# A change to a kernel

A Trainium2 kernel in raw Bass. Each change is traced through the code before it is run; then its result is given, and at the end why.

## The inputs

The reference program's inputs, by name, type and shape:

~~~text
x: float32 [2, 1024, 256]
ctx_768: float32 [2, 77, 192]
L0_attn_W_in: float32 [2064, 256]
L0_attn_b_in: float32 [2064]
L0_attn_in_ln_w: float32 [256]
L0_attn_in_ln_b: float32 [256]
L0_attn_W_out: float32 [256, 512]
L0_attn_out_ln_w: float32 [256]
L0_attn_out_ln_b: float32 [256]
L0_attn_smear_factor: float32 [16]
L0_attn_log_scale: float32 [16]
L0_xattn_Wq: float32 [256, 1024]
L0_xattn_Wk: float32 [192, 1024]
L0_xattn_Wv: float32 [192, 1024]
L0_xattn_Wout: float32 [1024, 256]
L0_xattn_bout: float32 [256]
L0_ffn_gate_w: bfloat16 [32, 256]
L0_ffn_bias: float32 [32]
L0_ffn_W1: bfloat16 [32, 256, 128]
L0_ffn_W3: bfloat16 [32, 256, 128]
L0_ffn_W2: bfloat16 [32, 128, 256]
L0_ffn_sw1: bfloat16 [128, 256]
L0_ffn_sw3: bfloat16 [128, 256]
L0_ffn_sw2: bfloat16 [256, 128]
L1_attn_Wq: float32 [256, 1024]
L1_attn_Wk: float32 [256, 256]
L1_attn_Wv: float32 [256, 256]
L1_attn_Wo: float32 [1024, 256]
L1_xattn_Wq: float32 [256, 256]
L1_xattn_bq: float32 [256]
L1_xattn_Wkv: float32 [512, 192]
L1_xattn_bkv: float32 [512]
L1_xattn_Wo: float32 [256, 256]
L1_xattn_bo: float32 [256]
L1_ffn_Ws1: float32 [256, 128]
L1_ffn_Ws2: float32 [128, 256]
L1_ffn_W1: float32 [8, 256, 128]
L1_ffn_W2: float32 [8, 128, 256]
L1_ffn_Wr: float32 [256, 8]
L2_attn_Wq: float32 [256, 256]
L2_attn_Wk: float32 [256, 256]
L2_attn_Wv: float32 [256, 256]
L2_attn_Wo: float32 [256, 256]
L2_xattn_Wq: float32 [256, 256]
L2_xattn_Wk: float32 [256, 192]
L2_xattn_Wv: float32 [256, 192]
L2_xattn_Wo: float32 [256, 256]
L2_xattn_bo: float32 [256]
L2_ffn_prototypes: float32 [32, 256]
L2_ffn_B: float32 [32, 16, 256]
L2_ffn_A: float32 [32, 256, 16]
L2_ffn_bias: float32 [32, 256]
L2_ffn_temp: float32 []
L3_attn_W_dq: float32 [128, 256]
L3_attn_W_uq: float32 [256, 128]
L3_attn_W_dkv: float32 [128, 256]
L3_attn_W_uk: float32 [256, 128]
L3_attn_W_uv: float32 [256, 128]
L3_attn_W_o: float32 [256, 256]
L3_xattn_g_x: float32 [256]
L3_xattn_b_x: float32 [256]
L3_xattn_g_c: float32 [192]
L3_xattn_b_c: float32 [192]
L3_xattn_Wq: float32 [256, 1024]
L3_xattn_Wk: float32 [192, 1024]
L3_xattn_Wv: float32 [192, 1024]
L3_xattn_Wo: float32 [1024, 256]
L3_ffn_ln_scale: float32 [256]
L3_ffn_ln_bias: float32 [256]
L3_ffn_attn_w: float32 [256, 256]
L3_ffn_attn_b: float32 [256]
L3_ffn_gate_w: float32 [8, 256]
L3_ffn_w1: float32 [8, 256, 1024]
L3_ffn_b1: float32 [8, 1024]
L3_ffn_w2: float32 [8, 1024, 256]
L3_ffn_b2: float32 [8, 256]
L3_ffn_next_w: float32 [256, 256]
L3_ffn_next_b: float32 [256]
~~~

## The kernel

This version passes the check below. Parts that the changes do not touch are left out, as marked.

~~~python
from contextlib import ExitStack, contextmanager
import concourse.bass as bass
from concourse import mybir
F32 = mybir.dt.float32
U32 = mybir.dt.uint32
BF16 = mybir.dt.bfloat16
ALU = mybir.AluOpType
ACT = mybir.ActivationFunctionType
AX = mybir.AxisListType
P = 128
D = 256
DC = D // P
B, T = 2, 1024
N = B * T
NT = N // P
TB = T // P
M = 77
CTX = 192
EPS = 1e-5
GT = 4
GN = GT * P
NG = N // GN
E0, K0 = 32, 4
# ... lines 24 to 38 left out
        self.eng, self.sem, self.n, self.turn, self.at = eng, sem, n, turn, 0
    def step(self, ins):
        ins.then_inc(self.sem, 1)
        self.at += 1
        return self.at
    def value(self, at=None):
        return self.turn * self.n + (self.at if at is None else at)
    def wait(self, at=None):
# ... lines 47 to 49 left out
class Phase:
    def __init__(self, k, name):
        self.k, self.name, self.ctx, self.sems, self.s = k, name, ExitStack(), [], {}
    def sb(self, name, shape, dt=F32):
        return self.ctx.enter_context(self.k.nc.sbuf_tensor(f"{self.name}_{name}", shape, dt))
# ... lines 55 to 58 left out
    def sems_of(self, names):
        self.s.update({n: self.sem(n) for n in names.split()})
# ... lines 61 to 70 left out
    def __init__(self, ph, x_in, bias=None, pre=None):
        self.ph, self.x_in, self.bias, self.pre = ph, x_in, bias, pre
# ... lines 73 to 90 left out
        ph = self.ph
# ... lines 92 to 95 left out
    def _norm(self, dve, ch, g, n, src, dst, done=None):
        ph = self.ph
# ... lines 98 to 118 left out
        ph = self.ph
        ch = Count(dve, ph.s["chain"], self.n_chain, g)
# ... lines 121 to 145 left out
        ph = self.ph
# ... lines 147 to 152 left out
        ph = self.ph
# ... lines 154 to 177 left out
        ch = Count(dve, ph.s["n_chain"], 0, 0)
# ... lines 179 to 226 left out
        self.tiles, self.scores, self.mask_at, self.maxima, self.exps = tiles, scores, mask_at, maxima, exps
        self.turns, self.values, self.group, self.first, self.last = turns, values, group, first, last
def causal_units(dh):
    per = min(TB, 512 // dh)
    units = []
# ... lines 232 to 241 left out
def cross_units(dh, keys, n_blocks):
    units = []
    step = P if n_blocks == 1 else 2 * P
    for u in range(NT // GT):
# ... lines 246 to 249 left out
        values = [[(n * 512 + j * P, kb[n]) for n in range(n_blocks)] for j in range(GT)]
        exps = [(j, j * step, j * step + n_blocks * M) for j in range(GT)]
# ... lines 252 to 255 left out
def attention(k, name, units, heads, dk, dh, qt, kt, v_all, o_all, kv_of=1, n_keys=N, key_rows=P):
    nc = k.nc
    cross = units[0].mask_at is None
    HB = min(2, heads)
    turns = heads // HB
    U = len(units)
# ... lines 262 to 265 left out
    before = [sum(len(u.turns) for u in units[:i]) for i in range(U + 1)]
    G = before[-1]
    OG = units[-1].group + 1
    per = units[0].per
    with Phase(k, name) as ph:
# ... lines 271 to 274 left out
        probs = ph.sb("probs", [P, 2, 1024])
        pt = ph.sb("pt", [P, 2, 1024])
        nmax = ph.sb("nmax", [P, 2, GT])
        sums = ph.sb("sums", [P, 2, per])
# ... lines 279 to 282 left out
        S = [k.ps[:, 0:2, :].rearrange("p b c -> p (b c)"), k.ps[:, 2:4, :].rearrange("p b c -> p (b c)")]
        TP = [k.ps[:, 4, :], k.ps[:, 5, :]]
        O = [k.ps[:, 6, :], k.ps[:, 7, :]]
        steps = [(p, u) for p in range(HB) for u in range(U)]
# ... lines 287 to 289 left out
        with nc.Block() as block:
# ... lines 291 to 315 left out
            def _(pe):
                pe.sem_inc(ph.s["values"], W)
                with times(pe, turns) as t:
# ... lines 319 to 335 left out
                    def turn(n):
# ... lines 337 to 340 left out
                        for a, group in enumerate(u.turns):
                            pe.wait_ge(ph.s["moved"], t * (HB * G) + g0 + a + 1)
                            for src, rows, dst in group:
                                at = dst % 512
                                ins = pe.transpose(TP[(g0 + a) % 2][0:rows, at:at + P], probs[:, n % 2, src:src + rows], k.ident[:])
                            ins.then_inc(ph.s["turned"], 1)
                    def values(n):
# ... lines 348 to 371 left out
                act.sem_inc(ph.s["exps"], 2)
# ... lines 373 to 386 left out
            def _(dve):
                dve.sem_inc(ph.s["moved"], 2)
                dve.sem_inc(ph.s["normed"], 2)
                with times(dve, turns) as t:
# ... lines 391 to 402 left out
                    def move(n):
# ... lines 404 to 407 left out
                        for a, group in enumerate(u.turns):
                            dve.wait_ge(ph.s["turned"], t * (HB * G) + g0 + a + 1)
                            rows = group[0][1]
                            lo, w = group[0][2], len(group) * P
# ... lines 412 to 435 left out
F16 = mybir.dt.float16
# ... lines 437 to 439 left out
        self.m0, self.m_row, self.m_chunk, self.q_fill = m0, m_row, m_chunk, q_fill
STACK_32 = Stack(32, [(0, 0, "h"), (0, 32, "h"), (0, 64, "l")], [(0, 0, "h"), (0, 32, "l"), (0, 64, "h")], [104], 102, 96, 102, 0)
STACK_16 = Stack(16, [(0, 0, "h"), (0, 16, "h"), (0, 32, "l"), (0, 48, "l")], [(0, 0, "h"), (0, 16, "l"), (0, 32, "h"), (0, 48, "l")],
                 [128], 126, 64, 126, 0, q_fill=0.0)
# ... lines 444 to 449 stand in the diff
        self.firsts, self.merge, self.units = firsts, merge, units
class First:
    def __init__(self, p, tile, n, step, key, w, chunk, masked):
        self.p, self.tile, self.n, self.step, self.key, self.w, self.chunk, self.masked = p, tile, n, step, key, w, chunk, masked
class Second:
    def __init__(self, key, vb, off, masked, first, last):
        self.key, self.vb, self.off, self.masked, self.first, self.last = key, vb, off, masked, first, last
class Plan:
    def __init__(self, steps, key_rows, n_keys, lead, invert_at, spread_at):
        self.steps, self.key_rows, self.n_keys = steps, key_rows, n_keys
        self.lead, self.invert_at, self.spread_at = lead, invert_at, spread_at
        self.units = [(s, u) for s, st in enumerate(steps) for u in st.units]
        self.first_unit = [sum(len(st.units) for st in steps[:s]) for s in range(len(steps) + 1)]
# ... lines 463 to 466 left out
    def lay(self, PR, C, ones):
        S = len(self.steps)
# ... lines 469 to 472 left out
        before = [add(it) for s in range(self.lead) for it in self.maxima(s)]
        for s, st in enumerate(self.steps):
            todo = self.maxima(s + self.lead) if s + self.lead < S else []
            cost = [0.15 + st.firsts[0].w / 900 if it[0] == "max" else 0.7 for it in todo]
            if s >= self.spread_at:
                at = len(todo) * 2 // 5
# ... lines 479 to 486 left out
            total, done, spent, all_cost = sum(p[2] for p in parts), 0, 0, sum(cost)
# ... lines 488 to 496 left out
def causal_plan(H, G, spread_at=2):
    gq = QC // P
    steps = []
# ... lines 500 to 507 left out
def context_plan(H, G):
    gq = QC // P
    steps = []
# ... lines 511 to 516 left out
class FirstSlot:
    def __init__(self, k, name, keep, plan, G, stack, q, kk, kv_of=1, q_pos=None, k_pos=None, side=None):
        self.plan, self.G, self.stack, self.q, self.kk, self.kv_of, self.q_pos, self.k_pos = plan, G, stack, q, kk, kv_of, q_pos, k_pos
# ... lines 520 to 525 left out
    def fill(self, pool):
        stack = self.stack
# ... lines 528 to 532 left out
        dh, G = self.stack.dh, self.G
        sp.wait_ge(self.s["filled"], 2)
        sp.sem_inc(self.s["loading"], 1)
# ... lines 536 to 541 left out
        sp.sem_inc(self.s["loading"], 1)
# ... lines 543 to 546 left out
        sp.sem_inc(self.s["loading"], 1)
# ... lines 548 to 551 left out
def packed_attention(k, name, plan, G, stack, q, kk, v_all, o_t, kv_of=1, q_pos=None, k_pos=None, gate=None, split=False, scratch=None, first=None):
    nc = k.nc
    dh = stack.dh
    MR = P // G
    own_sums = dh < MR
    C = len(stack.rows)
# ... lines 558 to 561 left out
    steps, units = plan.steps, plan.units
    S, U = len(steps), len(units)
    PR = G // 2
    GB = T // QC
    LEAD, INV, SPR = plan.lead, plan.invert_at, plan.spread_at
    pairs = not own_sums and G == 2
    SR = P // 4
    SLOTS = 5 if split else 4 if pairs else 3
    LAG = 2 if split else 0
# ... lines 571 to 577 left out
    KEEP = SPR + 1
    RAW = SPR + 2
    TBS = S // 2
    YC = G * QC // P
    n_ld = len(stack.q_parts) * GB + len(stack.k_parts) + (GB + 1 if q_pos is not None else 0)
    items, before, beside, rest = plan.lay(PR, C, not own_sums)
    turned_at = {s: a + 1 for a, (what, s, i) in enumerate(items) if what == "turn"}
    spread_of = {s: a + 1 for a, (what, s, i) in enumerate(items) if what == "spread"}
    def parts_of(s):
        return 2 if split or pairs and len(steps[s].units) % 2 == 0 and all(u.off == 0 for u in steps[s].units[0:2]) else 1
# ... lines 588 to 594 stand in the diff
        if first:
            ph.sems.extend(first.sems)
        in_scratch = FULL * G * QC
        probs = scratch[:, 0:in_scratch].rearrange("p (f g q) -> p f g q", g=G, q=QC) if split else ph.sb("probs", [P, SLOTS, G, QC])
        ph_hi, ph_lo = (ph.sb(n, [P, SLOTS, G, QC], F16) if split else None for n in ("p_hi", "p_lo"))
        v_hi, v_lo = (ph.sb(n, [P] + list(v_all.shape[1:]), F16) if split else None for n in ("v_hi", "v_lo"))
        nmax = ph.sb("nmax", [P, LEAD, 2, G, GQ])
        masked = wide_mask = None
        if in_reduce:
# ... lines 604 to 615 stand in the diff
        r_ld = [ph.sem(f"r_ld{i}") for i in range(KEEP)]
        SA = [k.ps[:, i, :] for i in range(2)]
        SB = [k.ps[0:KR, 2 + 2 * i:4 + 2 * i, :] for i in range(2)]
        X = [k.ps[:, 6, :], k.ps[:, 7, :] if own_sums else k.ps[:, 6, :]]
        Y = k.ps[:, 7, :]
        NX = 2 if own_sums else 1
        s_ = ph.s
        EV = 1 if own_sums else 2
        n_clear = 1 if own_sums else 2
        with nc.Block() as block:
            @block.sync
            def _(sp):
                def load(tb):
# ... lines 629 to 636 left out
                    sp.sem_inc(s_["loading"], 1)
# ... lines 638 to 642 left out
                    for c, r0, part in stack.k_parts:
                        rows = kk[part][hk * dh:(hk + KH) * dh].rearrange("(h d) n -> d h n", d=dh)
                        sp.dma_start(ks[slot][r0:r0 + dh, :, c, :], rows[:, :, b * plan.n_keys:(b + 1) * plan.n_keys]).then_inc(ld[slot], 16)
# ... lines 646 to 650 left out
                def maximum_rows(s):
                    st = steps[s]
                    sp.wait_ge(s_["maxed"], turned_at[s])
                    for i, m in enumerate((mh, ml)):
                        sp.dma_start(qs[(s // 2) % LOADS][R + i:R + i + 1, stack.m_chunk, st.q0 // QC, :, :], m[:, s % LEAD, :]).then_inc(m_ld[s % LEAD], 16)
# ... lines 656 to 666 stand in the diff
                    pool.memset(ks[i][stack.m0:R + 2, :, stack.m_chunk, :], 1.0).then_inc(s_["k_filled"], 1)
                pool.wait_ge(s_["k_filled"], LOADS - OWN)
                pool.memset(r_row[:], 0.0).then_inc(s_["cleared"], 1)
                if not own_sums:
                    pool.wait_ge(s_["cleared"], 1)
                    pool.memset(ones[:], 1.0).then_inc(s_["cleared"], 1)
                pool.wait_ge(s_["cleared"], n_clear)
                if split:
                    pool.wait_ge(s_["v_upper"], 1)
                    pool.tensor_tensor(v_lo[:], v_all[:], v_hi[:], ALU.subtract).then_inc(s_["v_lower"], 1)
                    for n, (s, u) in enumerate(units):
                        w = QC - u.off
# ... lines 679 to 698 stand in the diff
                        s, st = n, steps[n]
                        pool.wait_ge(s_["evac"], EV * (s + 1))
                        if own_sums:
                            pool.dma_start(y_col[:, 0, s % KEEP, :], o_raw[dh:P:MR, s % RAW, :]).then_inc(y_ld[s % KEEP], 16)
                        for half in range(0 if own_sums else parts_of(s)):
                            pool.dma_start(y_col[:, half, s % KEEP, :], sums[half * G * SR:(half + 1) * G * SR:SR, s % 2, :]).then_inc(y_ld[s % KEEP], 16)
                        if gate is not None:
                            b0 = st.batch * T + st.q0
                            raw = o_raw[:, s % RAW, :]
                            pool.tensor_tensor(raw, raw, gate[:, st.turn, b0:b0 + QC], ALU.mult).then_inc(s_["gated"], 1)
# ... lines 709 to 715 stand in the diff
                    what, s, i = items[a]
                    st = steps[s]
                    slot = (s // 2) % LOADS
                    sa = SA[a % 2]
                    if what == "max":
                        if i == 0 and s % 2 == 0:
                            if first and s == 0:
                                pe.wait_ge(first.s["loaded"], 16 * n_ld)
                            else:
                                pe.wait_ge(ld[slot], 16 * n_ld * (s // 2 // LOADS + (0 if first and slot == 0 else 1)))
                        if a >= 2:
                            pe.wait_ge(s_["maxed"], a - 1)
                        f = st.firsts[i]
                        for j in range(f.n):
                            col = j * f.step
                            q0 = (f.tile + j) * P
                            ins = pe.matmul(sa[:, col:col + f.w], qs[slot][0:stack.max_rows, 0, st.q0 // QC, f.p, q0:q0 + P],
                                            ks[slot][0:stack.max_rows, f.p if KH > 1 else 0, 0, f.key:f.key + f.w], start=True, stop=in_reduce or not f.masked)
                        if f.masked and not in_reduce:
                            ins = pe.matmul(sa[:, f.w - P:f.w], k.ident_b[:], k.mask[:], start=False, stop=True)
                    elif what == "turn":
                        pe.wait_ge(s_["maxed"], a)
                        if st.merge:
                            pe.wait_ge(s_["merged"], plan.merges[s + 1])
# ... lines 740 to 746 stand in the diff
                    s, u = units[n]
                    st = steps[s]
                    slot = (s // 2) % LOADS
                    if u.first and pr == 0:
                        pe.wait_ge(m_ld[s % LEAD], 32 * (s // LEAD + 1))
                    w = QC - u.off
                    x = n * PR + pr
                    if x >= 2:
                        pe.wait_ge(s_["exps"], x - 1)
# ... lines 756 to 763 left out
                def values(n):
                    s, u = units[n]
                    w = QC - u.off
                    if split:
                        pool_lows, dve_lows = lows(n)
                        pe.wait_ge(s_["low_pool"], pool_lows)
                        if dve_lows:
                            pe.wait_ge(s_["low_dve"], dve_lows)
                        if n == 0:
                            pe.wait_ge(s_["v_lower"], 1)
                        if u.first and s:
                            pe.wait_ge(s_["evac"], EV * (s - 1) + 1)
                        terms = [(v_hi, ph_hi), (v_lo, ph_hi), (v_hi, ph_lo)]
                        for t, (v, p_part) in enumerate(terms):
                            for p, h in enumerate(steps[s].heads):
                                ins = pe.matmul(X[0][p * MR:(p + 1) * MR, u.off:QC], v[:, u.vb, (h // kv_of) * MR:(h // kv_of + 1) * MR], p_part[:, n % SLOTS, p, 0:w],
                                                start=u.first and t == 0, stop=u.last and t == 2)
# ... lines 781 to 792 stand in the diff
                        if u.first and s:
                            pe.wait_ge(s_["evac"], EV * s)
                        for half, p_part in enumerate((ph_hi, ph_lo)):
                            for p in range(G):
                                r0 = (half * G + p) * SR
                                ins = pe.matmul(Y[r0:r0 + SR, u.off:QC], ones[:], p_part[:, n % SLOTS, p, 0:QC - u.off], start=u.first, stop=u.last)
                        ins.then_inc(s_["values"], 1)
# ... lines 800 to 817 left out
                for n in range(U):
                    for pr in range(PR):
                        if n + 1 < U:
                            scores(n + 1, pr)
                        for a in beside[n][pr]:
                            item(a)
                    done = range(n, n + 1)
                    if split:
                        done = range(n - LAG - 1, n - LAG + 1) if n % 2 and n > LAG else ()
                    for m in done:
# ... lines 828 to 840 stand in the diff
            def _(act):
                def evacuate(s):
                    act.wait_ge(s_["values"], plan.first_unit[s + 1])
# ... lines 844 to 850 stand in the diff
                if KR < P:
                    act.wait_ge(s_["zeroed"], 1)
                if split:
                    act.activation(v_hi[:], v_all[:], ACT.Copy).then_inc(s_["v_upper"], 1)
                for n, (s, u) in enumerate(units):
                    w = QC - u.off
                    if split:
                        if n - plan.first_unit[s] == LAG and s:
                            evacuate(s - 1)
                        if n >= SLOTS:
                            act.wait_ge(s_["values"], n - SLOTS + 1)
                        if n >= FULL:
                            lows_pool, lows_dve = lows(n - FULL)
                            if by_dve(n - FULL):
                                act.wait_ge(s_["low_dve"], lows_dve)
                            else:
                                act.wait_ge(s_["low_pool"], lows_pool)
                        act.wait_ge(s_["b_done"], n + 1)
                        act.activation(ph_hi[:, n % SLOTS, :, 0:w], SB[n % 2][:, :, 0:w], ACT.Exp)
                        act.activation(probs[:, n % FULL, :, 0:w], SB[n % 2][:, :, 0:w], ACT.Exp).then_inc(s_["exps"], 1)
# ... lines 871 to 883 stand in the diff
                    what, s, i = items[a]
                    st = steps[s]
                    sa = SA[a % 2]
                    dve.wait_ge(s_["a_done"], a + 1)
                    if what == "max":
# ... lines 889 to 891 left out
                        if f.masked and in_reduce:
                            dve.tensor_tensor_reduce(out=masked[:, a % 2, 0:f.w], in0=src, in1=wide_mask[:, QC - f.w:QC], scale=-1.0, scalar=3e38,
                                                     op0=ALU.add, op1=ALU.min, accum_out=high).then_inc(s_["maxed"], 1)
                        else:
                            dve.tensor_reduce(high, src, AX.X, ALU.max, negate=True).then_inc(s_["maxed"], 1)
                        if st.merge and i == len(st.firsts) - 1:
                            dve.wait_ge(s_["maxed"], a + 1)
                            both = [nmax[:, s % LEAD, c, :, :] for c in range(2)]
                            dve.tensor_tensor(both[0], both[0], both[1], ALU.min).then_inc(s_["merged"], 1)
                    elif what == "turn":
                        if s >= LEAD:
                            dve.wait_ge(m_ld[s % LEAD], 32 * (s // LEAD))
                        dve.tensor_copy(mh[:, s % LEAD, :], sa[0:G * GQ, 0:P]).then_inc(s_["split"], 1)
                        dve.wait_ge(s_["split"], s + 1)
                        dve.tensor_tensor(ml[:, s % LEAD, :], sa[0:G * GQ, 0:P], mh[:, s % LEAD, :], ALU.subtract).then_inc(s_["maxed"], 1)
                    else:
                        b0 = st.batch * T + st.q0
                        dve.wait_ge(s_["gated"] if gate is not None else s_["evac"], s + 1 if gate is not None else EV * s + 1)
                        dve.tensor_tensor(o_t[:, st.turn, b0:b0 + QC], sa, o_raw[:, s % RAW, :], ALU.mult).then_inc(s_["maxed"], 1)
                def invert(s):
                    dve.wait_ge(y_ld[s % KEEP], y_full[s])
                    y = y_col[:, 0, s % KEEP, :]
# ... lines 914 to 920 stand in the diff
                    dve.memset(probs[HALF:P], 0.0).then_inc(s_["zeroed"], 1)
                if in_reduce:
                    dve.memset(wide_mask[:, 0:QC - P], 0.0).then_inc(s_["mask_ready"], 1)
                    dve.tensor_copy(wide_mask[:, QC - P:QC], k.mask[:]).then_inc(s_["mask_ready"], 1)
                    dve.wait_ge(s_["mask_ready"], 2)
                for a in before:
# ... lines 927 to 934 left out
                        dve.tensor_tensor(ph_lo[:, n % SLOTS, :, 0:w], probs[:, n % FULL, :, 0:w], ph_hi[:, n % SLOTS, :, 0:w], ALU.subtract).then_inc(s_["low_dve"], 1)
# ... lines 936 to 941 left out
def project_columns(k, name, o_t, FC, wo, x_in, bias=None, pre=None):
    nc = k.nc
    with Phase(k, name) as ph:
# ... lines 945 to 950 left out
        Y = [k.ps[:, b:b + 2, :].rearrange("p b (t d) -> p (b t) d", d=D) for b in (2, 6)]
# ... lines 952 to 1020 left out
def project_out(k, name, o_all, F, wo, x_in, bias=None, pre=None, gate=None):
    nc = k.nc
    FC = F // P
    with Phase(k, name) as ph:
# ... lines 1025 to 1028 left out
        gated = ph.sb("gated", [P, 2, GT, F]) if gate is not None else None
# ... lines 1030 to 1033 left out
        if wo is not None:
            Y = [k.ps[:, b:b + 2, :].rearrange("p b (t d) -> p (b t) d", d=D) for b in (2, 6)]
# ... lines 1036 to 1167 left out
def l0_self_attention(k, x_in, x_out):
    nc, a = k.nc, k.a
    H, E = 16, 512
    DH = E // H
    EC = E // P
# ... lines 1173 to 1175 left out
    with ExitStack() as keep:
        v_all = keep.enter_context(nc.sbuf_tensor("l0_v_all", [P, NT, E], F32))
        gate = k.res[:, 0:EC * N].rearrange("p (c n) -> p c n", n=N)
        plan = causal_plan(H, 4)
        early = FirstSlot(k, "l0a", keep, plan, 4, STACK_32, qt, kt, q_pos=q_pos, k_pos=k_pos)
        with Phase(k, "l0p") as ph:
# ... lines 1182 to 1189 left out
            st = ph.sb("st", [P, 2, T])
# ... lines 1191 to 1193 left out
            ones = ph.sb("ones", [H, T])
# ... lines 1195 to 1205 left out
            DONE = 1 + CH + EC + TB
            with nc.Block() as block:
# ... lines 1208 to 1283 left out
                def _(act):
# ... lines 1285 to 1288 left out
                    for b in range(B):
                        done = b * DONE
# ... lines 1291 to 1313 left out
                def _(dve):
# ... lines 1315 to 1322 left out
                    for b in range(B):
                        done = b * DONE
# ... lines 1325 to 1377 left out
def project_in(k, ph, jobs, loads, rope=None, split=False, ahead=None, early=None):
# ... lines 1379 to 1381 left out
    st = ph.sb("st", [P, 2, T])
# ... lines 1383 to 1394 left out
    with nc.Block() as block:
# ... lines 1396 to 1454 left out
        def _(act):
# ... lines 1456 to 1459 left out
            for b in range(B):
                for j, job in enumerate(jobs):
# ... lines 1462 to 1484 left out
                    else:
                        F = job.parts(0)[0][1]
# ... lines 1487 to 1555 left out
def l0_cross_to_l1_self_attention(k, x_in, x_out):
    nc, a = k.nc, k.a
    H, KV, DH = 16, 4, 64
# ... lines 1559 to 1563 left out
        plan = causal_plan(H, 2, 3)
# ... lines 1565 to 1610 left out
def l3_self_attention(k, x_in, x_out):
    nc, a = k.nc, k.a
    H, DH = 16, 16
    qt, kt = halves_of(k, "l3_q", D), halves_of(k, "l3_k", D)
    with ExitStack() as keep:
        MR = 2 * DH
# ... lines 1617 to 1654 left out
        plan = causal_plan(H, 4)
# ... lines 1656 to 1670 left out
def context(k, name, kt, v_all, F, wk, wv, bk=None, bv=None, norm=None, pad=None):
    nc, a = k.nc, k.a
    FC = F // P
    CR = CTX - P
    NM = B * M
    W = min(F, 512)
    with Phase(k, name) as ph:
# ... lines 1678 to 1682 left out
        st = ph.sb("st", [P, FC, NM])
# ... lines 1684 to 1695 left out
        split = isinstance(kt, dict)
# ... lines 1697 to 1801 left out
def cross_attention(k, name, H, DH, wq, wk, wv, wo, scale, bq=None, bk=None, bv=None, bo=None,
                    norm=None, shared_keys=False):
    nc = k.nc
    F = H * DH
    FC = F // P
    stack = None if shared_keys else {16: STACK_16, 64: STACK_64}[DH]
# ... lines 1808 to 1812 left out
    with ExitStack() as keep:
        G = 4 if DH <= 32 else 2
# ... lines 1815 to 1820 left out
        if stack:
            plan = context_plan(H, G)
# ... lines 1823 to 1849 left out
def cross_operators(k, name, H, DH, shared, m_all, vp, wqt, wk, wv, wo, scale, norm=None, columns=None):
    nc, a = k.nc, k.a
    F = H * DH
    FC = F // P
    CR = CTX - P
    NM = B * M
    per = P // DH
    with Phase(k, name) as ph:
# ... lines 1858 to 1862 left out
        first = [(wks[:, 0, :], wk[0:P, :]), (wks[0:CR, 1, :], wk[P:CTX, :])]
        if norm is None:
            first += [(ca[:], a["ctx_T"][0:P, :]), (cb[0:CR, :], a["ctx_T"][P:CTX, :])]
        else:
# ... lines 1867 to 1871 left out
            first = [(rows[:], a["ctx_rows"]), (na[:], norm[0:P, :]), (nb[:], norm[P:CTX, :])] + first
# ... lines 1873 to 1881 left out
        with nc.Block() as block:
# ... lines 1883 to 1944 left out
            def place(n):
# ... lines 1946 to 2028 left out
        k, s_, b = self.k, self.s, g % 2
        ch = self.chain = self.chain or Count(dve, s_["chain"], 0, 0)
# ... lines 2031 to 2044 left out
        k, s_, b, ch = self.k, self.s, g % 2, self.chain
# ... lines 2046 to 2065 left out
class Routes:
    def __init__(self, ph, out):
        self.ph, self.s, self.out = ph, ph.s, out
# ... lines 2069 to 2073 left out
        ph.sems_of("wall_ld scattered")
# ... lines 2075 to 2077 left out
                                bounds_check=SLOTS0 - 1, oob_is_err=False).then_inc(self.s["scattered"], 16)
class Router:
    def __init__(self, ph, keep):
        self.ph, self.keep, self.s, self.chain = ph, keep, ph.s, None
# ... lines 2082 to 2088 stand in the diff
        self.upto = ph.sb("upto", [P, 2, E0, GT])
        self.m8, self.miss = ph.sb("m8", [P, GT, 8]), ph.sb("miss", [P, GT, K0])
        self.need, self.total, self.inv = (ph.sb(n, [P, GT]) for n in ("need", "total", "inv"))
        ph.sems_of("gate_ld prepared logits_done sc_ready route_chain mask_ready placed routed")
        self.logits = k.ps[:, 6, 0:GT * E0].rearrange("p (t e) -> p t e", e=E0)
        self.place = k.ps[:, 7, 0:GT * E0].rearrange("p (t e) -> p t e", e=E0)
# ... lines 2095 to 2098 left out
    def prepare(self, pool):
        for t in (self.ones, self.reset, self.resets):
            pool.memset(t[:], 1.0).then_inc(self.s["prepared"], 1)
        pool.wait_ge(self.s["prepared"], 3)
        pool.memset(self.reset[:, :, 0:1], 0.0).then_inc(self.s["prepared"], 1)
# ... lines 2104 to 2112 stand in the diff
        for j in range(GT):
            t = g * GT + j
            for d in range(DC):
                ins = pe.matmul(self.logits[:, j, :], k.xtr[:, d, t * P:(t + 1) * P], self.wg[:, d, :], start=d == 0, stop=d == DC - 1)
        ins.then_inc(self.s["logits_done"], 1)
# ... lines 2118 to 2125 stand in the diff
        if g:
            act.wait_ge(self.s["routed"], g)
        act.activation(self.sc[:], self.logits, ACT.Sigmoid).then_inc(self.s["sc_ready"], 1)
# ... lines 2129 to 2135 stand in the diff
        for j in range(GT):
            ch.step(dve.max(self.m8[:, j, :], sel[:, j, :]))
        ch.wait()
        least = self.m8[:, :, K0 - 1:K0].to_broadcast([P, GT, E0])
# ... lines 2140 to 2148 left out
        ch.step(dve.tensor_tensor(rank[:], rank[:], self.need[:, :, None].to_broadcast([P, GT, E0]), ALU.is_le))
        ch.wait()
        ch.step(dve.tensor_tensor(eq[:], eq[:], rank[:], ALU.mult))
        ch.wait()
# ... lines 2153 to 2158 stand in the diff
            ch.step(dve.tensor_tensor(by_expert[:, :, 0], by_expert[:, :, 0], self.upto[:, (g - 1) % 2, :, GT - 1], ALU.add))
            ch.wait()
# ... lines 2161 to 2167 stand in the diff
        ch.wait()
        ch.step(dve.reciprocal(self.inv[:], self.total[:]))
        ch.wait()
        ch.step(dve.tensor_tensor(self.share[:], self.share[:], self.inv[:, :, None].to_broadcast([P, GT, E0]), ALU.mult))
# ... lines 2172 to 2175 left out
        ch = self.chain
        dve.wait_ge(self.s["placed"], g + 1)
        ch.step(dve.scalar_tensor_tensor(out=self.kept[:], in0=self.place, scalar=float(CAP0), in1=self.mask[:], op0=ALU.is_lt, op1=ALU.mult))
# ... lines 2179 to 2191 left out
def cross_rows(k, name, H, shared, m_all, vp, xq, bo=None, keep=None):
    nc = k.nc
    KS = M * (B if shared else 1)
    CW = H * KS
# ... lines 2196 to 2201 left out
    with Phase(k, name) as ph:
# ... lines 2203 to 2206 left out
        probs = ph.sb("probs", [P, 2, CW])
        pt = ph.sb("pt", [P, 2, NC, P])
        nmax, sums, rinv = (ph.sb(n, [P, 2, H]) for n in ("nmax", "sums", "rinv"))
# ... lines 2210 to 2218 left out
        S = k.ps[:, 0:3, :].rearrange("p b c -> p (b c)")
        TP = [k.ps[:, 3, :], k.ps[:, 4, :]]
        Y = k.ps[:, 5, 0:D]
        XT = k.ps[:, 6:8, :]
        s_ = ph.s
        with nc.Block() as block:
# ... lines 2225 to 2267 left out
            def _(pe):
# ... lines 2269 to 2276 left out
                def turn(t, a):
# ... lines 2278 to 2339 left out
            def _(act):
                def exps(t):
# ... lines 2342 to 2376 left out
            def _(dve):
# ... lines 2378 to 2380 left out
                    dve.tensor_reduce(nmax[:, t % 2, :], S[:, 0:CW].rearrange("p (h m) -> p h m", m=KS), AX.X, ALU.max, negate=True).then_inc(s_["maxed"], 1)
                def move(t, a):
# ... lines 2383 to 2387 left out
                    if a == NBT - 1 and chunks[-1][1] < P:
                        c = batches[a][-1]
                        at, rest = c % 4, chunks[-1][1]
# ... lines 2391 to 2442 left out
def fused_cross(k, name, H, DH, wqt, wk, wv, wo, scale, bo=None, norm=None, shared=False, own=None, route=None):
    sets = 1 if shared else B
    CW = H * M * (B if shared else 1)
# ... lines 2446 to 2451 left out
def l0_cross_attention(k, route):
    a = k.a
    H, DH = 8, 128
# ... lines 2455 to 2551 left out
def experts(k, name, E, acc, gates, xt_all, w1, w2, w3=None, half=False):
    nc = k.nc
    I = P
    gated = w3 is not None
    mats = [m for m in (w1, w3) if m is not None]
    NM = len(mats)
    with Phase(k, name) as ph:
# ... lines 2559 to 2568 left out
        Y = [k.ps[:, 4 + 2 * s:6 + 2 * s, :].rearrange("p b (t d) -> p (b t) d", d=D) for s in range(2)]
        xs = [x_parts[:, i] for i in range(2)] if half else [xt_all]
        hs = [h_parts[:, i] for i in range(2)] if half else [hid]
        LEAD = 2
# ... lines 2573 to 2582 left out
                        sp.sem_inc(ph.s["loading"], 1)
# ... lines 2584 to 2651 left out
                dve.sem_inc(ph.s["added"], 2)
# ... lines 2653 to 2685 left out
def routed_experts(k, name, route):
# ... lines 2687 to 2691 left out
    with Phase(k, name) as ph:
# ... lines 2693 to 2706 left out
        H = [k.ps[:, 2 + i, :].rearrange("p (m n) -> p m n", n=CAP0) for i in range(2)]
        Y = [k.ps[:, 4 + i, :].rearrange("p (t d) -> p t d", d=D) for i in range(2)]
        AH = [k.ps[:, 4 * i:4 * i + 2, :] for i in range(2)]
        AY = [k.ps[:, 4 * i + 2:4 * i + 4, :].rearrange("p b (t d) -> p (b t) d", d=D) for i in range(2)]
        s_ = ph.s
# ... lines 2712 to 2897 left out
def l2_feed_forward(k, x_in, x_out):
# ... lines 2899 to 2902 left out
    HT = NT // 2
    with Phase(k, "f2") as ph:
        wb, wa, bias = ph.sb("wb", [P, DC, ER]), ph.sb("wa", [P, RC, D]), ph.sb("wbias", [E, D])
        pt, pt2 = ph.sb("pt", [P, DC, E]), ph.sb("pt2", [P, DC, E])
        ones, reset = ph.sb("ones", [P, P]), ph.sb("reset", [P, HT, E])
        temp, p2, x2 = ph.sb("temp", [P, 2]), ph.sb("p2", [P, E]), ph.sb("x2", [P, NT])
        sq = ph.sb("sq", [P, NT, D])
        d2, w, wts, mask, gt, eq, rank = (ph.sb(n, [P, NT, E]) for n in ("d2", "w", "wts", "mask", "gt", "eq", "rank"))
# ... lines 2911 to 2919 left out
        s_ = ph.s
# ... lines 2921 to 2924 left out
        Y = [k.ps[:, 5, 0:D], k.ps[:, 6, 0:D]]
        pp = k.ps[:, 4, 0:E]
        xp = k.ps[:, 7, :].rearrange("p (t e) -> p t e", e=E)
        with nc.Block() as block:
# ... lines 2929 to 2941 left out
            def _(pe):
# ... lines 2943 to 2955 left out
                def turn(t):
# ... lines 2957 to 3007 left out
            def _(act):
# ... lines 3009 to 3028 left out
                def exps(h):
# ... lines 3030 to 3267 left out
class Kernel:
    def __init__(self, nc, a):
# ... lines 3270 to 3273 left out
        self.mask = nc.alloc_sbuf_tensor("mask", [P, P], BF16)
        self.mask_t = nc.alloc_sbuf_tensor("mask_t", [P, P], BF16)
        self.res = nc.alloc_sbuf_tensor("res", [P, 2 * NT * D], F32)
# ... lines 3277 to 3307 left out
def layouts(i):
# ... lines 3309 to 3320 left out
    freq = np.float32(1.0) / np.float32(10000.0) ** (np.arange(0, 64, 2, dtype=np.float32) / np.float32(64))
    angle = np.tile(freq, 4)[:, None] * np.arange(T, dtype=np.float32)[None, :]
    rope = [(f(angle.astype(np.float64)) * 64 ** -0.25).astype(np.float32) for f in (np.cos, np.sin)]
    c = {k: np.asarray(v) for k, v in i.items()}
    r = {
# ... lines 3326 to 3332 stand in the diff
        "L0_attn_W_in": c["L0_attn_W_in"].T,
        "L0_attn_b_col": cols(np.concatenate([c["L0_attn_b_in"][:1024], c["L0_attn_b_in"][1536:2048]])),
        "L0_attn_b_y": c["L0_attn_b_in"][2048:].reshape(16, 1),
        "L0_attn_b_row": rows(c["L0_attn_b_in"][1024:1536]),
        "L0_attn_by_head": np.stack([cols(np.repeat(c["L0_attn_smear_factor"], 32)), cols(np.repeat(c["L0_attn_log_scale"], 32))], 1),
# ... lines 3338 to 3414 left out
~~~

## The check

Each version is built for the chip and then run in the instruction-level simulator with its race detector on. The run must end, and the outputs must be finite and agree with the reference within bounds. A version can fail by a data race, a semaphore race, a deadlock, NaN or inf, wrong values, a read of memory that it has not written, or a refusal by the build. The simulator fills memory that was never written with NaN and refuses most reads of bytes that still belong to an earlier tile.

## Change 1, to the kernel above

~~~diff
--- before.py
+++ after.py
@@ -444,6 +444,7 @@
 STACK_64 = Stack(64, [(0, 0, "h"), (0, 64, "h"), (1, 0, "l")], [(0, 0, "h"), (0, 64, "l"), (1, 0, "h")], [128, 128], 128, 64, 126, 1, q_fill=0.0)
 QC = 512
 HALF = P // 2
+RAISE = 1024.0
 class Step:
     def __init__(self, turn, batch, q0, heads, firsts, merge, units):
         self.turn, self.batch, self.q0, self.heads = turn, batch, q0, heads
@@ -588,7 +589,11 @@
     y_full = [16 * sum(parts_of(j) for j in range(s % KEEP, s + 1, KEEP)) for s in range(S)]
     join = [sum(parts_of(j) == 2 for j in range(s)) for s in range(S + 1)]
     invert_after = [[s for s in range(S) if s + INV < S and plan.first_unit[s + INV + 1] - 1 == n] for n in range(U)]
-    in_reduce = plan.key_rows == P and not split
+    paired = not own_sums and G == 4
+    in_reduce = plan.key_rows == P
+    adds = [0]
+    for n in range(1, U, 2):
+        adds.append(adds[-1] + PR + (units[n][1].off != units[n - 1][1].off))
     with Phase(k, name) as ph:
         qs = [first.qs if first and i == 0 else ph.sb(f"qs{i}", [P, C, GB, G, QC], F16) for i in range(LOADS)]
         ks = [first.ks if first and i == 0 else ph.sb(f"ks{i}", [P, KH, C, plan.n_keys], F16) for i in range(LOADS)]
@@ -604,12 +609,14 @@
             masked, wide_mask = ph.sb("masked", [P, 2, QC], BF16), ph.sb("wide_mask", [P, QC], BF16)
         mh, ml = ph.sb("mh", [G * GQ, LEAD, P], F16), ph.sb("ml", [G * GQ, LEAD, P], F16)
         o_raw = ph.sb("o_raw", [P, RAW, QC])
+        both = ph.sb("both", [P, G, QC]) if paired else None
         sums = None if own_sums else scratch[:, in_scratch:in_scratch + 2 * QC].rearrange("p (i q) -> p i q", q=QC) if split else ph.sb("sums", [P, 2, QC])
         ones = None if own_sums else ph.sb("ones", [P, SR], F16 if split else F32)
         y_col, r_col = ph.sb("y_col", [P, 2, KEEP, YC]), ph.sb("r_col", [P, KEEP, YC])
-        r_row = ph.sb("r_row", [P, KEEP, QC])
-        spread = ph.sb("spread", [P, P])
-        ph.sems_of("cleared zeroed k_filled q_filled a_done maxed merged split b_done exps values evac recips loading gated c_ld joined v_upper v_lower low_pool low_dve mask_ready")
+        r_parts = ph.sb("r_parts", [P, 2, KEEP, YC], F16)
+        r_row = ph.sb("r_row", [P, KEEP, QC], F16)
+        spread = ph.sb("spread", [P, P], F16)
+        ph.sems_of("cleared zeroed k_filled q_filled a_done maxed merged split b_done exps values evac recips inverted loading gated c_ld joined v_upper v_lower low_pool low_dve mask_ready added totaled")
         ld = [ph.sem(f"ld{i}") for i in range(LOADS)]
         m_ld = [ph.sem(f"m_ld{i}") for i in range(LEAD)]
         y_ld = [ph.sem(f"y_ld{i}") for i in range(KEEP)]
@@ -656,11 +663,26 @@
                 sp.dma_start(spread[:], k.a["c_spread"][0 if G == 4 else 1]).then_inc(s_["c_ld"], 16)
                 for tb in range(OWN, min(LOADS, TBS)):
                     load(tb)
+                def sum_columns(s):
+                    sp.wait_ge(s_["evac"], EV * (s + 1))
+                    for half in range(parts_of(s)):
+                        sp.dma_start(y_col[:, half, s % KEEP, :], sums[half * G * SR:(half + 1) * G * SR:SR, s % 2, :]).then_inc(y_ld[s % KEEP], 16)
+                def inverse_row(s):
+                    sp.wait_ge(s_["recips"], s + 1)
+                    for x in range(2):
+                        sp.dma_start(r_row[x * G:(x + 1) * G, s % KEEP, :], r_parts[:, x, s % KEEP, :]).then_inc(r_ld[s % KEEP], 16)
                 for s in range(S):
+                    if (split or paired) and s > LEAD:
+                        sum_columns(s - LEAD - 1)
                     maximum_rows(s)
+                    if (split or paired) and s > LEAD:
+                        inverse_row(s - LEAD - 1)
                     tb = (s - LEAD - 1) // 2 + LOADS
                     if s >= LEAD and s % 2 and tb < TBS:
                         load(tb)
+                for s in range(S - LEAD - 1, S) if split or paired else ():
+                    sum_columns(s)
+                    inverse_row(s)
             @block.gpsimd
             def _(pool):
                 for i in range(OWN, LOADS):
@@ -679,20 +701,31 @@
                         if not by_dve(n):
                             pool.wait_ge(s_["exps"], n + 1)
                             pool.tensor_tensor(ph_lo[:, n % SLOTS, :, 0:w], probs[:, n % FULL, :, 0:w], ph_hi[:, n % SLOTS, :, 0:w], ALU.subtract).then_inc(s_["low_pool"], 1)
-                        at = n - plan.first_unit[s]
-                        if at == LAG and s:
-                            pool.wait_ge(s_["evac"], EV * s)
-                            for half in range(2):
-                                pool.dma_start(y_col[:, half, (s - 1) % KEEP, :], sums[half * G * SR:(half + 1) * G * SR:SR, (s - 1) % 2, :]).then_inc(y_ld[(s - 1) % KEEP], 16)
-                        if at == 1 and s >= 2:
-                            pool.wait_ge(s_["recips"], s - 1)
-                            pool.dma_start(r_row[0:G, (s - 2) % KEEP, :], r_col[:, (s - 2) % KEEP, :]).then_inc(r_ld[(s - 2) % KEEP], 16)
-                    pool.wait_ge(s_["evac"], EV * S)
-                    for half in range(2):
-                        pool.dma_start(y_col[:, half, (S - 1) % KEEP, :], sums[half * G * SR:(half + 1) * G * SR:SR, (S - 1) % 2, :]).then_inc(y_ld[(S - 1) % KEEP], 16)
-                    for s in (S - 2, S - 1):
-                        pool.wait_ge(s_["recips"], s + 1)
-                        pool.dma_start(r_row[0:G, s % KEEP, :], r_col[:, s % KEEP, :]).then_inc(r_ld[s % KEEP], 16)
+                    return
+                def gated(s):
+                    st = steps[s]
+                    pool.wait_ge(s_["evac"], EV * s + 1)
+                    b0 = st.batch * T + st.q0
+                    raw = o_raw[:, s % RAW, :]
+                    pool.tensor_tensor(raw, raw, gate[:, st.turn, b0:b0 + QC], ALU.mult).then_inc(s_["gated"], 1)
+                if paired:
+                    for n in range(1, U, 2):
+                        s, u = units[n]
+                        d = u.off - units[n - 1][1].off
+                        a_, b_ = probs[:, (n - 1) % SLOTS, :, :], probs[:, n % SLOTS, :, :]
+                        w = QC - u.off
+                        if n >= 2:
+                            pool.wait_ge(s_["totaled"], n // 2)
+                        pool.wait_ge(s_["exps"], PR * n)
+                        if d:
+                            pool.tensor_copy(both[:, :, 0:d], a_[:, :, 0:d]).then_inc(s_["added"], 1)
+                        for pr in range(PR):
+                            heads = slice(2 * pr, 2 * pr + 2)
+                            pool.wait_ge(s_["exps"], PR * n + pr + 1)
+                            pool.tensor_tensor(both[:, heads, d:d + w], a_[:, heads, d:d + w], b_[:, heads, 0:w], ALU.add).then_inc(s_["added"], 1)
+                        if s and n == plan.first_unit[s] + 1:
+                            gated(s - 1)
+                    gated(S - 1)
                     return
                 for n in range(S + INV - 1):
                     if n < S:
@@ -709,7 +742,8 @@
                     s = n - INV + 1
                     if s >= 0:
                         pool.wait_ge(s_["recips"], s + 1)
-                        pool.dma_start(r_row[0:G, s % KEEP, :], r_col[:, s % KEEP, :]).then_inc(r_ld[s % KEEP], 16)
+                        for x in range(2):
+                            pool.dma_start(r_row[x * G:(x + 1) * G, s % KEEP, :], r_parts[:, x, s % KEEP, :]).then_inc(r_ld[s % KEEP], 16)
             @block.tensor
             def _(pe):
                 def item(a):
@@ -740,7 +774,7 @@
                         ins = pe.transpose(sa[0:G * GQ, 0:P], nmax[:, s % LEAD, 0, :, :].rearrange("p g t -> p (g t)"), k.ident[:])
                     else:
                         pe.wait_ge(s_["maxed"], a - 1)
-                        pe.wait_ge(r_ld[s % KEEP], 16 * (s // KEEP + 1))
+                        pe.wait_ge(r_ld[s % KEEP], 32 * (s // KEEP + 1))
                         ins = pe.matmul(sa, spread[:], r_row[:, s % KEEP, :], start=True, stop=True)
                     ins.then_inc(s_["a_done"], 1)
                 def scores(n, pr):
@@ -781,12 +815,20 @@
                         return
                     pe.wait_ge(s_["exps"], PR * (n + 1))
                     if u.first and s >= NX:
-                        pe.wait_ge(s_["evac"], EV * (s - NX + 1))
+                        pe.wait_ge(s_["evac"], EV * (s - 1) + 1 if paired else EV * (s - NX + 1))
                     for p, h in enumerate(steps[s].heads):
                         v = v_all[:, u.vb, (h // kv_of) * MR:(h // kv_of + 1) * MR]
                         ins = pe.matmul(X[s % 2][p * MR:(p + 1) * MR, u.off:QC], v, probs[:, n % SLOTS, p, 0:w], start=u.first, stop=u.last)
-                    if own_sums:
+                    if own_sums or paired:
                         ins.then_inc(s_["values"], 1)
+                def pair_totals(n):
+                    s, u = units[n - 1]
+                    pe.wait_ge(s_["added"], adds[n // 2 + 1])
+                    if u.first and s:
+                        pe.wait_ge(s_["evac"], EV * s)
+                    for p in range(G):
+                        ins = pe.matmul(Y[p * SR:(p + 1) * SR, u.off:QC], ones[:], both[:, p, 0:QC - u.off], start=u.first, stop=units[n][1].last)
+                    ins.then_inc(s_["totaled"], 1)
                 def totals(n):
                     s, u = units[n]
                     if split:
@@ -828,13 +870,17 @@
                         values(m)
                     for a in beside[n][PR]:
                         item(a)
-                    for m in done if not own_sums else ():
+                    for m in done if not own_sums and not paired else ():
                         totals(m)
+                    if paired and n % 2 == 0 and n:
+                        pair_totals(n - 1)
                     for a in beside[n][PR + 1]:
                         item(a)
                 for n in range(U - LAG, U):
                     values(n)
                     totals(n)
+                if paired:
+                    pair_totals(U - 1)
                 for a in rest:
                     item(a)
             @block.scalar
@@ -844,7 +890,12 @@
                     if s >= RAW:
                         act.wait_ge(s_["maxed"], spread_of[s - RAW])
                     act.activation(o_raw[:, s % RAW, :], X[s % 2], ACT.Copy).then_inc(s_["evac"], 1)
+                    if not paired:
+                        evacuate_sums(s)
+                def evacuate_sums(s):
                     if not own_sums:
+                        if paired:
+                            act.wait_ge(s_["totaled"], plan.first_unit[s + 1] // 2)
                         if s >= 2:
                             act.wait_ge(y_ld[(s - 2) % KEEP], y_full[s - 2])
                         act.activation(sums[:, s % 2, :], Y, ACT.Copy).then_inc(s_["evac"], 1)
@@ -871,13 +922,19 @@
                         continue
                     if n >= SLOTS:
                         act.wait_ge(s_["values"], n - SLOTS + 1)
+                        if paired:
+                            act.wait_ge(s_["added"], adds[(n - SLOTS) // 2 + 1])
                     for pr in range(PR):
                         x = n * PR + pr
                         act.wait_ge(s_["b_done"], x + 1)
                         act.activation(probs[0:KR, n % SLOTS, 2 * pr:2 * pr + 2, 0:w], SB[x % 2][:, :, 0:w], ACT.Exp).then_inc(s_["exps"], 1)
                     if u.first and s:
                         evacuate(s - 1)
+                    if paired and s and n == plan.first_unit[s] + 1:
+                        evacuate_sums(s - 1)
                 evacuate(S - 1)
+                if paired:
+                    evacuate_sums(S - 1)
             @block.vector
             def _(dve):
                 def item(a):
@@ -914,7 +971,12 @@
                     if parts_of(s) == 2:
                         dve.tensor_tensor(y, y, y_col[:, 1, s % KEEP, :], ALU.add).then_inc(s_["joined"], 1)
                         dve.wait_ge(s_["joined"], join[s + 1])
-                    dve.reciprocal(r_col[:, s % KEEP, :], y).then_inc(s_["recips"], 1)
+                    r, hi, lo = r_col[:, s % KEEP, :], r_parts[:, 0, s % KEEP, :], r_parts[:, 1, s % KEEP, :]
+                    dve.reciprocal(r, y).then_inc(s_["inverted"], 1)
+                    dve.wait_ge(s_["inverted"], 2 * s + 1)
+                    dve.tensor_scalar(hi, r, RAISE, None, ALU.mult).then_inc(s_["inverted"], 1)
+                    dve.wait_ge(s_["inverted"], 2 * s + 2)
+                    dve.scalar_tensor_tensor(out=lo, in0=r, scalar=RAISE, in1=hi, op0=ALU.mult, op1=ALU.subtract).then_inc(s_["recips"], 1)
                 for i in range(OWN, LOADS):
                     dve.memset(qs[i][stack.m0:R + 2, stack.m_chunk, :, :, :], stack.q_fill).then_inc(s_["q_filled"], 1)
                 if KR < P:
@@ -2082,7 +2144,8 @@
         k = ph.k
         self.wgb, self.wg = ph.sb("wgb", [P, DC, E0], BF16), ph.sb("wg", [P, DC, E0])
         self.bias, self.slot = ph.sb("gate_bias", [P, E0]), ph.sb("slot", [P, E0])
-        self.before, self.ones = ph.sb("before", [P, P]), ph.sb("ones", [P, P])
+        self.before, self.before_b, self.ones = ph.sb("before", [P, P]), ph.sb("before_b", [P, P], BF16), ph.sb("ones", [P, P], BF16)
+        self.mask_b, self.earlier_b = ph.sb("mask_b", [P, GT, E0], BF16), ph.sb("earlier_b", [P, GT, E0], BF16)
         self.sc, self.sel, self.mask, self.gt, self.eq, self.rank, self.reset, self.earlier, self.kept, self.share = (
             ph.sb(n, [P, GT, E0]) for n in ("sc", "sel", "mask", "gt", "eq", "rank", "reset", "earlier", "kept", "share"))
         self.by_expert, self.resets = ph.sb("by_expert", [P, E0, GT]), ph.sb("resets", [P, E0, GT])
@@ -2104,9 +2167,10 @@
         pool.memset(self.resets[:, :, 0:1], 0.0).then_inc(self.s["prepared"], 1)
         pool.wait_ge(self.s["gate_ld"], 64)
         pool.tensor_copy(self.wg[:], self.wgb[:]).then_inc(self.s["prepared"], 1)
+        pool.tensor_copy(self.before_b[:], self.before[:]).then_inc(self.s["prepared"], 1)
     def logits_of(self, pe, g):
         k = self.ph.k
-        pe.wait_ge(self.s["prepared"], 6)
+        pe.wait_ge(self.s["prepared"], 7)
         pe.wait_ge(self.s["xts_ready"], g + 1)
         if g:
             pe.wait_ge(self.s["routed"], g)
@@ -2118,8 +2182,8 @@
     def places_of(self, pe, g):
         pe.wait_ge(self.s["mask_ready"], g + 1)
         for j in range(GT):
-            pe.matmul(self.place[:, j, :], self.before[:], self.mask[:, j, :], start=True, stop=False)
-            ins = pe.matmul(self.place[:, j, :], self.ones[:], self.earlier[:, j, :], start=False, stop=True)
+            pe.matmul(self.place[:, j, :], self.before_b[:], self.mask_b[:, j, :], start=True, stop=False)
+            ins = pe.matmul(self.place[:, j, :], self.ones[:], self.earlier_b[:, j, :], start=False, stop=True)
         ins.then_inc(self.s["placed"], 1)
     def score(self, act, g):
         act.wait_ge(self.s["logits_done"], g + 1)
@@ -2129,7 +2193,7 @@
     def choose(self, dve, g):
         ch = self.chain = self.chain or Count(dve, self.s["route_chain"], 0, 0)
         sel, gt, eq, rank, mask, by_expert = self.sel, self.gt, self.eq, self.rank, self.mask, self.by_expert
-        dve.wait_ge(self.s["prepared"], 6)
+        dve.wait_ge(self.s["prepared"], 7)
         dve.wait_ge(self.s["sc_ready"], g + 1)
         ch.step(dve.tensor_tensor(sel[:], self.sc[:], self.bias[:, None, :].to_broadcast([P, GT, E0]), ALU.add))
         ch.wait()
@@ -2153,6 +2217,7 @@
         ch.step(dve.tensor_tensor(mask[:], gt[:], eq[:], ALU.add))
         ch.wait()
         ch.step(dve.tensor_copy(by_expert[:], mask[:].rearrange("p t e -> p e t")))
+        ch.step(dve.tensor_copy(self.mask_b[:], mask[:]))
         ch.step(dve.tensor_tensor(self.share[:], self.sc[:], mask[:], ALU.mult))
         ch.wait()
         if g:
@@ -2161,7 +2226,7 @@
         ch.step(dve.tensor_tensor_scan(self.upto[:, g % 2].rearrange("p e t -> p (e t)"), self.resets[:].rearrange("p e t -> p (e t)"),
                                        by_expert[:].rearrange("p e t -> p (e t)"), 0.0, ALU.mult, ALU.add))
         ch.wait()
-        dve.tensor_tensor(self.earlier[:], self.upto[:, g % 2].rearrange("p e t -> p t e"), mask[:], ALU.subtract).then_inc(self.s["mask_ready"], 1)
+        dve.tensor_tensor(self.earlier_b[:], self.upto[:, g % 2].rearrange("p e t -> p t e"), mask[:], ALU.subtract).then_inc(self.s["mask_ready"], 1)
         ch.step(dve.tensor_reduce(self.total[:], self.share[:], AX.X, ALU.add))
         ch.wait()
         ch.step(dve.tensor_scalar(self.total[:], self.total[:], 1e-12, None, ALU.max))
@@ -3326,7 +3391,7 @@
         "c_ident": np.eye(P, dtype=np.float32),
         "c_mask": np.where(np.arange(P)[None, :] > np.arange(P)[:, None], np.float32(-1e30), np.float32(0)),
         "c_mask_t": np.where(np.arange(P)[:, None] > np.arange(P)[None, :], np.float32(-1e30), np.float32(0)),
-        "c_spread": np.stack([np.repeat(np.eye(P, g, dtype=np.float32), P // g, 1) for g in (4, 2)]),
+        "c_spread": np.stack([np.repeat((np.eye(P, g) + np.eye(P, g, -g)) / RAISE, P // g, 1) for g in (4, 2)]).astype(np.float16),
         "x": c["x"].reshape(N, D),
         "L0_attn_in_ln_w": cols(c["L0_attn_in_ln_w"]),
         "L0_attn_in_ln_b": cols(c["L0_attn_in_ln_b"]),
~~~

### Trace

1. The hunks in order.
- `RAISE = 1024.0`; `paired`, `in_reduce` (now also true for split with `key_rows == P`), `adds`.
- New `both` [P,G,QC] fp32 and `r_parts` F16; `r_row` and `spread` become F16; semaphores `inverted`, `added`, `totaled`.
- sync: `sum_columns` and `inverse_row` for split or paired.
- gpsimd: split loses its column DMAs, paired gets an adding loop, the others send two `r_parts` rows.
- tensor: `r_ld` wait of 32, `values` increments when paired, `pair_totals` into `Y` (bank 7).
- scalar: `evacuate_sums` split off, an `added` wait.
- vector: `invert` writes hi and lo.
- Router: bf16 `before_b`, `ones`, `mask_b`, `earlier_b`; `prepared` 6 to 7.
- `c_spread` fp16 with two diagonals.

2. Which attention is paired? `own_sums = dh < MR`. Layer 0 has G = 4, `STACK_32`, MR = 32, so it is paired. `l3` has dh 16 and MR 32, so `own_sums` holds. The DH 64 stacks have G = 2. In layer 0 `pairs` is false, hence SLOTS = 3, `parts_of` = 1, EV = 2, NX = 1, PR = 2. `KEEP` = 3 and `RAW` = 4 with `spread_at=2`.

3. Pair shapes. For n = 1 with offsets 0 and 128, d = 128 and w = 384. `both[:, :, 0:d]` takes a's first 128 columns, and the add fills 128..511. `QC - u.off` of the earlier unit equals d + w. The increments are 1 + 2 = 3, and `adds` counts `PR + (off differs)` = 3. `pair_totals(1)` waits `adds[1]`; n = 3 waits `adds[2]`. The causal builder's lines are left out. A 512-column step over 128-row key tiles gives 4 or 8 units, both even, so pairs do not straddle steps. Every byte PE reads is written by the counted instructions.

4. Is `both` or a probs slot overwritten too early? Pool at n = 3 waits `totaled` >= 1, meaning pair 0 has been consumed. ACT at n = 3 rewrites slot 0 and waits `values` >= 1 and `adds[1]`; n = 4 rewrites unit 1 and waits `adds[1]`; n = 5 rewrites unit 2 and waits `adds[2]`. Both readers of each slot are covered, since `values` is incremented by the values matmul and `added` by Pool. Pool reads unit n only after `exps` reaches `PR * n + pr + 1`.

5. Does that make a cycle? ACT unit 5 needs pair 1 added, which needs `totaled` 1, which PE does at loop trip n = 2 after `values(2)`. That needs exps of unit 2 only. PE trip 4 issues `scores(5)` and `values(4)`, needing unit 4's exps, whose ACT wait is `values` 2 and `adds[1]`. `pair_totals(3)` then needs exps of unit 3. No cycle. The last trip is n = U-1 (odd); the trip before ran `pair_totals(U-3)`, and `pair_totals(U-1)` follows the loop.

6. Step boundaries. `evac` is 2s+1 after `evacuate(s)` and 2s+2 after `evacuate_sums(s)`. ACT runs `evacuate(s-1)` after the first unit's exps, and `evacuate_sums(s-1)` one unit later, waiting `totaled >= first_unit[s] // 2`. PE supplies that at trip n = first, after `values(first)`, which waits `evac` 2(s-1)+1, already given. `pair_totals(first+1)` at trip first+2 waits `EV * s`, given at ACT unit first+1. Bank 6 is read before PE restarts it; likewise bank 7. So no PSUM collision. The four `start` matmuls lie in separate 32-partition quadrants, which the Trainium skill's PSUM page says are independent zero regions.

7. Gating: `gated(s-1)` waits `EV * (s-1) + 1`, which is the `o_raw` copy. DVE's spread waits `gated` s+1. ACT's reuse after RAW = 4 steps waits `maxed` of that spread. Ordered.

8. Can the sync queue jam? At trip s it does `sum_columns(s-LEAD-1)`, `maximum_rows(s)`, `inverse_row(s-LEAD-1)`. With j = s-LEAD-1: the sums of j arrive early in step j+1; the turn of j+1+LEAD is also placed in step j+1 by `self.maxima(s + self.lead)`. The reciprocal follows at the end of step j+INV, by `invert_after`.
The old split pool loop waited `recips` s-1 at the second unit of step s, so INV = 1 there; layer 0's value is unprinted. With INV = 1, spread(j) at step j+SPR (2 or 3) finds its row sent. The next `maximum_rows` belongs to step j+2. The `load` placed after it frees steps `s-LEAD-1` and its successor, which do not wait on later column DMAs. The tail covers S-LEAD-1 to S-1, the loop 0 to S-LEAD-2: each step once.

9. Reuse of the small buffers. `sums` slot s%2: ACT waits `y_full[s-2]`. `y_col` slot: sync earlier waited `recips` of s-1, past the reader of s-KEEP. `r_row` and `r_parts` slot: the DVE spread of s-KEEP waits `a_done` in step s-1, before `invert(s)` raises `recips`; PE itself had waited for all 32 of `r_ld`. Each of these DMA waits asks for the full count of the DMAs sent, so no partial count can satisfy it.

10. Is Pool's clear of `r_row` ordered before the sync DMA? Pool waits `cleared >= n_clear`, then raises `added` (paired) or `v_lower` (split). PE waits on those, then ACT's `evac` follows, and sync waits on `evac`. `ones` is ordered for PE the same way. Closed.

11. `invert`: `inverted` goes to 2s+1 on the reciprocal, 2s+2 on hi, and each is waited for before its reader. The Trainium skill's VectorE page says that the DRAIN does not make a same-engine read-after-write safe, and names the semaphore as one cure. `recips` is on lo, after hi completed. Values: a sum is about 1 to 1024, so r times 1024 is about 1 to 1024, inside fp16; lo keeps the residue. `c_spread` rows 0..G-1 and G..2G-1 each hold 2^-10, exact in fp16, and the DMA rows are `x * G`. The remaining rows are zero. No scale is lost. The DMAs are F16 to F16; `c_spread` needs an fp16 DRAM declaration, made in lines left out from this array.

12. `in_reduce` for split. PE drops the mask matmul and stops its group; DVE adds `wide_mask`, allocated and filled under the same flag, after `mask_ready >= 2`. `masked` slot a%2 is safe, as PE waits `maxed` a-1 before item a. Split memory shrinks: +3072 for the masks, -4096 for `r_row` with KEEP = 4. Layer 0 grows by 8192 - 3072 - 256 + 192 = 5056 bytes; its total cannot be formed.

13. Router. `prepared` is 3 + 2 + 1 + 1 = 7. `before_b` is copied after `gate_ld` 64. `mask_b` precedes a full `ch.wait()`, then `earlier_b` raises `mask_ready`. Counts up to 16 and 0/1 values are exact in bf16. The `placed` wait stands before the same chain continues, and `self.mask` is still read there, so the next group cannot overwrite first. Pool's operands are all SBUF. Nothing reduces into a narrow dtype.

14. No fault was found. The riskiest access is Pool's read of two probs slots beside ACT's rewriting, closed by `act.wait_ge(s_["added"], adds[(n - SLOTS) // 2 + 1])`. What remains open is layer 0's space, its INV and the declared dtype of `c_spread`. The forecast is a pass.

Verdict before the run: it passes the check (chance of passing: 79 in 100).

### Result

The version passed the check. It also gave the right result on a Trainium2 chip.

## Why change 1 passed

A near version deadlocked:

~~~text
DeadlockException: Deadlock detected!
simulate(): machine quiescent with 53 timeline(s) still parked — deadlock:
  core 0 I-1067: parked on SemWait { wait: SyncWait { sync_type: semaphore, id: 127, ant_name: Some("l0a_totaled"), wait_mode: sem_ge_imm, wait_value: Some(2), wait_reg: None }, receive_overhead_ns: 8 }
  core 0 I-1625: parked on SemWait { wait: SyncWait { sync_type: semaphore, id: 114, ant_name: Some("l0a_evac"), wait_mode: sem_ge_imm, wait_value: Some(2), wait_reg: None }, receive_overhead_ns: 29 }
[cut]
~~~

From that version to this one:

~~~diff
--- before.py
+++ after.py
@@ -816,5 +816,5 @@
                     pe.wait_ge(s_["exps"], PR * (n + 1))
                     if u.first and s >= NX:
-                        pe.wait_ge(s_["evac"], EV * (s - NX + 1))
+                        pe.wait_ge(s_["evac"], EV * (s - 1) + 1 if paired else EV * (s - NX + 1))
                     for p, h in enumerate(steps[s].heads):
                         v = v_all[:, u.vb, (h // kv_of) * MR:(h // kv_of + 1) * MR]
~~~

The weakest place is the step boundary. After the change, ACT evacuates step 0 in two parts: `evacuate(0)` raises `evac` to 1, and `evacuate_sums(0)` raises it to 2 only after `totaled >= plan.first_unit[1] // 2`. With four units that is 2. PE raises `totaled` to 2 with `pair_totals(3)`, which trip n = 4 issues after `values(4)`.

The near version made `values(4)` wait for `EV * (s - NX + 1)`, which is 2. So `values(4)` waited for the sums, the sums for `totaled` 2, and `totaled` 2 for the matmuls behind `values(4)`. The message shows both ends: `l0a_totaled` at 2 and `l0a_evac` at 2. ACT and PE wait for these values; Pool at n = 5 and sync's `sum_columns(0)` wait for the same values, and the engines are not named.

The passing line waits for `EV * (s - 1) + 1`, here 1: bank 6 has been copied, which is all `values(4)` needs before it restarts that bank. Bank 7 keeps its own `EV * s` wait in `pair_totals`. The deciding rule comes from the code: a wait must not need an increment that depends on a later instruction of the same in-order queue. The chip gave the right result for the passing version; no chip run of the near version is shown.

The trace in hindsight. Step 6 decided it: it follows `totaled` to trip n = first, "after `values(first)`, which waits `evac` 2(s-1)+1, already given", and gives bank 7 its separate `EV * s` wait. That is the cycle the near version closed. Step 5 correctly finds no cycle through the probs slots, and it names `values(4)` but not its `evac` wait at the boundary; step 14 ranks the slots first, though the near failure lay at the boundary.

Step 3's unit counts and offsets, step 8's INV, step 11's fp16 DRAM declaration and step 12's KEEP = 4 for split rest on left-out lines. The pass settles the open doubts over layer 0's space, the declared dtype and whether the sync queue ends.

To carry over. When one evacuation is split into two increments that occur at different times, recompute every wait on that semaphore, and check that none demands an increment which depends on work issued later on the waiting engine's own queue.
